# A change to a kernel

A Trainium2 kernel in raw Bass. Each change is traced through the code before it is run; then its result is given, and at the end why.

## The inputs

The reference program's inputs, by name, type and shape:

~~~text
L0_attn_resid: float32 [4, 1024, 256]
L0_attn_norm_w: float32 [256]
L0_attn_skip_w: float32 [512, 256]
L0_attn_in_w: float32 [512, 256]
L0_attn_conv_w: float32 [512, 4]
L0_attn_conv_b: float32 [512]
L0_attn_wd1: float32 [128, 512]
L0_attn_wd2: float32 [512, 128]
L0_attn_wd2_b: float32 [512]
L0_attn_wB: float32 [16, 512]
L0_attn_wC: float32 [16, 512]
L0_attn_A_log: float32 [512, 16]
L0_attn_W_D: float32 [512]
L0_attn_out_w: float32 [256, 512]
L0_ffn_Wr: float32 [256, 8]
L0_ffn_W1: float32 [8, 256, 512]
L0_ffn_V1: float32 [8, 256, 512]
L0_ffn_W2: float32 [8, 512, 256]
~~~

## The kernel

This version passes the check below. Parts that the changes do not touch are left out, as marked.

~~~python
import concourse.bass as bass
from concourse import mybir
from contextlib import ExitStack
F32 = mybir.dt.float32
I32 = mybir.dt.int32
ALU = mybir.AluOpType
ACT = mybir.ActivationFunctionType
AX = mybir.AxisListType
P = 128
BATCH, SEQ, D = 4, 1024, 256
E, N, R, TAPS = 512, 16, 128, 4
EXPERTS, FF, TOPK = 8, 512, 2
EPS = 1e-5
TOKENS = BATCH * SEQ
KD, KE = D // P, E // P
CH = 256
SUB = CH // P
CHUNKS = TOKENS // CH
CPB = SEQ // CH
TT = TOKENS // P
JT = TOKENS * TOPK // P + EXPERTS
STAT_VAR, STAT_RMS, STAT_LN, STAT_LOGITS, STAT_MASK, STAT_END = 1, 9, 18, 21, 40, 58
SLOTS = JT * P
WE = KD * FF
assert WE == (FF // P) * D
F_PLACES = [1, 4, 6, 8, 10, 11, 13, 14, 16, 17, 20, 21, 22, 23, 24, 25, 26, 28]
B_PLACES = [(5, ("B1",)), (7, ("B2", 0)), (7, ("CV", 0)), (9, ("B2", 1)), (9, ("CV", 1)), (10, ("X2", 0)),
            (12, ("CV", 2)), (14, ("CV", 3)), (15, ("X2", 1)), (18, ("B3",)), (19, ("B4",)), (20, ("SP",)),
            (21, ("DL",)), (23, ("U",)), (27, ("B5",))]
O_PLACES = [(2, ("O1",)), (3, ("O2", 0)), (5, ("O2", 1)), (12, ("O3", 0)), (15, ("O3", 1))]
LAST_O = 15
FIRST_FFN, LAST_FFN = 2, 14
TPC = JT // (LAST_FFN - FIRST_FFN)
assert TPC * 3 == len(F_PLACES)
def pieces(c):
    at = [[] for _ in range(2 * N)]
    if c >= 1:
        for k, piece in O_PLACES:
            at[k].append(piece + (c - 1,) if len(piece) > 1 else (piece[0], 0, c - 1))
    if c + 1 < CHUNKS:
        for k, piece in B_PLACES:
            at[k].append(piece + (c + 1,) if len(piece) > 1 else (piece[0], 0, c + 1))
    if c == 0:
        for i in range(TT // 2 + 1):
# ... lines 45 to 61 left out
        first = len(F_PLACES) - 2
# ... lines 63 to 67 left out
def prologue():
    return [(p + (0,) if len(p) > 1 else (p[0], 0, 0)) for _, p in B_PLACES]
def epilogue():
    return [(p + (CHUNKS - 1,) if len(p) > 1 else (p[0], 0, CHUNKS - 1)) for _, p in O_PLACES] + \
        [("S", TT - 2), ("S", TT - 1)]
def ahead(t):
    if t == 0 or t == TT - SUB:
        return [t, t + 1]
    return [] if t + 1 in (TT - SUB, TT) else [t + 1]
def banks_of(piece):
    kind = piece[0]
# ... lines 79 to 96 left out
    def walk(piece):
        for b in banks_of(piece):
            uses[b, piece] = count[b]
            count[b] += 1
    for piece in order:
# ... lines 102 to 107 left out
    for piece in epilogue():
        walk(piece)
    return uses, begins
def mamba_moe(nc, x, norm_w, skip_wT, in_wT, conv_w, conv_b, wd1T, wd2T, wd2_b, wBCT, A_log, W_D, out_wT,
              Wr, W1, V1, W2, ident, tri, cst, out):
    USES, BEGINS = count_uses()
    ctx = ExitStack()
    with ctx:
        def sb(name, shape, dt=F32):
            return ctx.enter_context(nc.sbuf_tensor(name, shape, dt))
        def sem(name):
            return ctx.enter_context(nc.semaphore(name))
        xbuf = nc.dram_tensor("xbuf", (SLOTS, D), F32, kind="Internal").ap()
        ybuf = nc.dram_tensor("ybuf", (SLOTS, D), F32, kind="Internal").ap()
        mbuf = nc.dram_tensor("mbuf", (TOKENS, D), F32, kind="Internal").ap()
# ... lines 123 to 125 left out
        v1 = sb("v1", [P, EXPERTS * WE])
        w2 = sb("w2", [P, EXPERTS * WE])
# ... lines 128 to 134 left out
        cw = sb("cw", [P, KE, TAPS])
        cb = sb("cb", [P, KE])
        db = sb("db", [P, KE])
        Am = sb("Am", [P, KE, N])
        WD = sb("WD", [P, KE])
# ... lines 140 to 142 left out
        st6 = sb("st6", [P, 2, 6])
        mv = sb("mv", [P, TT, 2])
        sq = sb("sq", [P, TT])
        ta = sb("ta", [P, TT])
        rstd = sb("rstd", [P, TT])
        nmr = sb("nmr", [P, TT])
        s2 = sb("s2", [P, TT])
        nm2 = sb("nm2", [P, TT])
        r1 = sb("r1", [P, TT])
# ... lines 152 to 155 left out
        te = sb("te", [1, JT], I32)
        xch = sb("xch", [P, 2, SUB, D])
        rnT = sb("rnT", [P, 2, KD, CH])
        xin = sb("xin", [P, KE, TAPS - 1 + CH])
        xc = sb("xc", [P, KE, CH])
# ... lines 161 to 168 left out
        BC = sb("BC", [P, 2, SUB, 2 * N])
# ... lines 170 to 175 left out
        xT = sb("xT", [P, 2, KD, P])
# ... lines 177 to 179 left out
        gT = sb("gT", [P, FF])
        mst = sb("mst", [P, 2, D])
        xall = w1[:, :].rearrange("p (t d) -> p t d", t=TT)
# ... lines 183 to 186 left out
        bps = [ctx.enter_context(nc.psum_tensor(f"bps{i}", [P, 512], F32)) for i in range(2)]
        hps = [ctx.enter_context(nc.psum_tensor(f"hps{i}", [P, 512], F32)) for i in range(2)]
        bank = {b: ctx.enter_context(nc.psum_tensor(f"bank{b}", [P, 512], F32)) for b in "HVXG"}
        ld_small = sem("ld_small")
        ld_x = [sem(f"ld_x{i}") for i in range(4)]
        bst = sem("bst")
        ones_set = sem("ones_set")
        ld_w = sem("ld_w")
        ld_xch = [sem("ld_xch0"), sem("ld_xch1")]
        zero_set = sem("zero_set")
        zeroed = sem("zeroed")
        wprep = sem("wprep")
        aprep = sem("aprep")
        stat = sem("stat")
        sact = sem("sact")
        full = {b: sem("full_" + b) for b in "HVXG"}
        free = {b: sem("free_" + b) for b in "HVXG"}
        z_done = sem("z_done")
        halo = sem("halo")
        conv = sem("conv")
        cvs = sem("cvs")
        tqb = sem("tqb")
        x2r = sem("x2r")
        dtr = sem("dtr")
        spx = sem("spx")
        dlt = sem("dlt")
        uu = sem("uu")
        tqo = sem("tqo")
# ... lines 215 to 238 left out
        sbuf_m = [tok[:, 2, :], tok[:, 3, :]]
        def at_least(eng, s, value):
            if value > 0:
                eng.wait_ge(s, value)
        def wait_full(eng, b, piece):
            at_least(eng, full[b], USES[b, piece] + 1)
        def wait_free(eng, b, piece):
            at_least(eng, free[b], USES[b, piece])
        def wait_taken(eng, b, piece):
            at_least(eng, free[b], USES[b, piece] + 1)
        NSMALL = 18
        @block.sync
        def _(sp):
            for t in range(0, TT, 8):
                sp.dma_start(xall[:, t:t + 8, :], x_rows[t * P:(t + 8) * P, :].rearrange("(t p) d -> p t d", p=P)).then_inc(ld_x[t // 8], 16)
            def load_chunk(c):
                if c >= 2:
                    wait_full(sp, "G", ("B1", 0, c - 2))
                sp.dma_start(xch[:, c % 2, :, :], x_rows[c * CH:(c + 1) * CH, :].rearrange("(s p) d -> p s d", p=P)).then_inc(ld_xch[c % 2], 16)
            def load_tile(j):
                if j >= 2:
                    wait_full(sp, "X", ("FB", j - 3))
                sp.dma_start(tok[:, j % 2, :], xbuf[j * P:(j + 1) * P, :]).then_inc(ld_xs[j % 2], 16)
            def do(piece):
                kind = piece[0]
                if kind == "B1" and piece[2] + 1 < CHUNKS:
                    load_chunk(piece[2] + 1)
                elif kind == "O3":
                    s, c = piece[1], piece[2]
                    wait_taken(sp, "HV"[s], piece)
                    t = SUB * c + s
                    sp.dma_start(mbuf[t * P:(t + 1) * P, :], mst[:, s, :]).then_inc(m_out[s], 16)
                elif kind == "D" and piece[1] == TT // 2 - 1:
                    sp.wait_ge(xn_r, 2 * TT)
                    sp.dma_start(w1[:, :].rearrange("p (e k f) -> p e k f", e=EXPERTS, k=KD), W1.rearrange("e (k p) f -> p e k f", p=P)).then_inc(ld_w, 16)
                elif kind == "RB":
                    sp.wait_ge(stat, STAT_END)
                    sp.dma_start(v1[:, :].rearrange("p (e k f) -> p e k f", e=EXPERTS, k=KD), V1.rearrange("e (k p) f -> p e k f", p=P)).then_inc(ld_w, 16)
                    sp.dma_start(w2[:, :].rearrange("p (e k f) -> p e k f", e=EXPERTS, k=FF // P), W2.rearrange("e (k p) f -> p e k f", p=P)).then_inc(ld_w, 16)
                elif kind == "FB" and piece[1] == -1:
                    for i in range(4):
                        sp.wait_ge(disp[i], 16 * 2 * TT // 4)
                    load_tile(0)
                    load_tile(1)
                elif kind == "FA" and piece[1] + 2 < JT:
                    load_tile(piece[1] + 2)
                elif kind == "FC" and piece[1] > 0:
                    j = piece[1] - 1
                    wait_taken(sp, "X", piece)
                    sp.dma_start(ybuf[j * P:(j + 1) * P, :], tok[:, 2 + j % 2, :]).then_inc(y_out[j % 2], 16)
                elif kind == "S":
                    t = piece[1]
                    if t == 0:
                        for k in range(2):
                            sp.wait_ge(y_out[k], 16 * JT // 2)
                    for tn in ahead(t):
                        i = tn % 2
                        sp.wait_ge(m_out[i], 16 * (tn // 2 + 1))
                        at_least(sp, o_out[i], 16 * (tn // 2))
                        sp.dma_start(sbuf_x[i], x_rows[tn * P:(tn + 1) * P, :]).then_inc(ld_s[i], 16)
                        sp.dma_start(sbuf_m[i], mbuf[tn * P:(tn + 1) * P, :]).then_inc(ld_s[i], 16)
                    sp.wait_ge(sums, 3 * (t + 1))
                    sp.dma_start(out_rows[t * P:(t + 1) * P, :], sbuf_m[t % 2]).then_inc(o_out[t % 2], 16)
            load_chunk(0)
            for piece in prologue():
                do(piece)
            for c in range(CHUNKS):
                for place in pieces(c):
                    for piece in place:
                        do(piece)
            for piece in epilogue():
                do(piece)
            for i in range(2):
                sp.wait_ge(o_out[i], 16 * TT // 2)
                sp.wait_ge(m_out[i], 16 * TT // 2)
                sp.wait_ge(y_out[i], 16 * JT // 2)
        @block.scalar
        def _(act):
            for dst, src in [
                (idn[:, :], ident), (trim, tri), (csts, cst),
                (inw[:, :, :], in_wT.rearrange("(k p) e -> p k e", p=P)),
# ... lines 320 to 325 left out
                (wrt[:, :, :], Wr.rearrange("(k p) e -> p k e", p=P)),
                (cw[:, :, :], conv_w.rearrange("(k p) w -> p k w", p=P)),
                (cb[:, :], conv_b),
                (db[:, :], wd2_b),
                (Am[:, :, :], A_log.rearrange("(k p) n -> p k n", p=P)),
                (WD[:, :], W_D),
                (nw[:, :], norm_w),
            ]:
                act.dma_start(dst, src).then_inc(ld_small, 16)
            act.wait_ge(zero_set, 2)
            act.dma_start(xbuf.rearrange("(p a) d -> p a d", p=P),
                          gT[:, 0:D].unsqueeze(1).to_broadcast([P, JT, D])).then_inc(zeroed, 16)
            act.wait_ge(ld_small, 16 * (NSMALL - 1))
            nc.scalar.activation(Am[:, :, :], Am[:, :, :], ACT.Exp).then_inc(aprep, 1)
            act.wait_ge(stat, STAT_VAR)
            nc.scalar.activation(sq[:, :], ta[:, :], ACT.Sqrt).then_inc(sact, 1)
            act.wait_ge(stat, STAT_RMS)
            nc.scalar.activation(sq[:, :], ta[:, :], ACT.Sqrt).then_inc(sact, 1)
            act.wait_ge(stat, STAT_LN)
            act.wait_ge(wprep, 6)
            def exps(u):
                c, n = divmod(u, N)
                if n == 0:
                    act.wait_ge(dlt, c + 1)
                for e in range(KE):
                    at_least(act, s_scan, 4 * (u - 2) + e + 1)
                    nc.scalar.activation(aexp[:, u % 2, e, :], delta[:, c % 2, e, :], ACT.Exp,
                                         scale=Am[:, e, n:n + 1]).then_inc(s_a, 1)
            def do(piece):
                kind = piece[0]
                if kind == "B1":
                    c = piece[2]
                    act.wait_ge(ld_xch[c % 2], 16 * (c // 2 + 1))
                    for s in range(SUB):
                        t = SUB * c + s
                        nc.scalar.activation(xch[:, c % 2, s, :], xch[:, c % 2, s, :], ACT.Identity,
                                             bias=nm2[:, t:t + 1], scale=s2[:, t:t + 1]).then_inc(z_done, 1)
                    wait_full(act, "G", piece)
                    if c >= 2:
# ... lines 365 to 369 left out
                elif kind == "B2":
# ... lines 371 to 373 left out
                    if q == 0:
                        if c % CPB == 0:
                            src = edge[:, :, :]
                        else:
                            src = xin[:, :, CH:CH + TAPS - 1]
                        nc.scalar.activation(xin[:, :, 0:TAPS - 1], src, ACT.Copy).then_inc(halo, 1)
                    act.wait_ge(halo, c + 1)
                    wait_full(act, b, piece)
                    nc.scalar.activation(xin[:, 2 * q:2 * q + 2, TAPS - 1:], bank[b][:, :].rearrange("p (k t) -> p k t", k=2),
                                         ACT.Copy).then_inc(free[b], 1)
                elif kind == "X2":
                    q, c = piece[1], piece[2]
                    act.wait_ge(conv, KE * c + 2 * q + 2)
                    at_least(act, x2r, 2 * c + q)
                    nc.scalar.activation(tqB[:, :, :], xc[:, 2 * q:2 * q + 2, :], ACT.Tanh, scale=0.5).then_inc(tqb, 1)
                elif kind == "B3":
                    c = piece[2]
# ... lines 391 to 432 left out
                elif kind == "O3":
# ... lines 434 to 437 left out
                    at_least(act, m_out[s], 16 * c)
                    nc.scalar.activation(mst[:, s, :], bank[b][:, 0:D], ACT.Identity, bias=nmr[:, t:t + 1]).then_inc(free[b], 1)
                elif kind == "R":
                    i = piece[1]
                    if i < TT // 2:
                        if i >= 2:
                            wait_full(act, "V", ("R", i - 2))
                        for t in (2 * i, 2 * i + 1):
                            nc.scalar.activation(tok[:, t % 4, :], xall[:, t, :], ACT.Identity, bias=nmr[:, t:t + 1],
                                                 scale=rstd[:, t:t + 1]).then_inc(xn_r, 1)
                        for k, t in enumerate((2 * i, 2 * i + 1)):
                            wait_full(act, "HV"[k], piece)
# ... lines 450 to 452 left out
                elif kind == "RA":
                    act.wait_ge(stat, STAT_LOGITS)
                    nc.scalar.activation(rt[:, 1], rt[:, 0], ACT.Exp).then_inc(sact, 1)
                elif kind == "D":
                    for t in (2 * piece[1], 2 * piece[1] + 1):
# ... lines 458 to 461 left out
                        nc.scalar.activation(tok[:, t % 4, :], xall[:, t, :], ACT.Identity, bias=nmr[:, t:t + 1],
                                             scale=rstd[:, t:t + 1]).then_inc(xn_r, 1)
                elif kind == "FA":
                    j = piece[1]
# ... lines 466 to 470 left out
                    if j > 0:
                        if j > 1:
                            wait_full(act, "X", ("FC", j - 1))
                        nc.scalar.activation(gT[:, :], bank["G"][:, :], ACT.Copy).then_inc(free["G"], 1)
                elif kind == "FB":
                    j = piece[1]
                    if j >= 0:
                        wait_full(act, "V", piece)
                        at_least(act, s_g, j)
                        nc.scalar.activation(vs[:, :], bank["V"][:, :], ACT.Copy).then_inc(free["V"], 1)
                    if j + 1 < JT:
                        wait_full(act, "X", piece)
                        if j < 0:
                            act.wait_ge(lgt, TT)
                        nc.scalar.activation(xT[:, (j + 1) % 2, :, :], bank["X"][:, 0:D].rearrange("p (k t) -> p k t", k=KD),
                                             ACT.Copy).then_inc(free["X"], 1)
                elif kind == "FC" and piece[1] > 0:
                    j = piece[1] - 1
                    wait_full(act, "X", piece)
                    if j < 2:
                        act.wait_ge(disp[2 + j % 2], 16 * 2 * TT // 4)
                    else:
                        act.wait_ge(y_out[j % 2], 16 * (j // 2))
                    nc.scalar.activation(tok[:, 2 + j % 2, :], bank["X"][:, 0:D], ACT.Copy).then_inc(free["X"], 1)
            for piece in prologue():
                do(piece)
            exps(0)
            for c in range(CHUNKS):
                at = pieces(c)
                for n in range(N):
                    if N * c + n + 1 < N * CHUNKS:
                        exps(N * c + n + 1)
# ... lines 503 to 507 left out
        def _(pool):
            nc.gpsimd.memset(gT[:, :], 0.0).then_inc(zero_set, 1)
            nc.gpsimd.memset(edge[:, :, :], 0.0).then_inc(zero_set, 1)
            pool.wait_ge(ld_small, 16 * (NSMALL - 1))
            for w, k in ((wd1[:, :, :], 0.5), (wbc[:, :, 0:N], 0.25), (wbc[:, :, N:2 * N], 0.5), (WD[:, :], 0.5),
                         (outw[:, :, :], 0.5)):
                nc.gpsimd.tensor_scalar(w, w, k, 1.0, ALU.mult, ALU.mult).then_inc(wprep, 1)
            pool.wait_ge(aprep, 1)
            nc.gpsimd.tensor_scalar(Am[:, :, :], Am[:, :, :], -1.0, 1.0, ALU.mult, ALU.mult).then_inc(wprep, 1)
            pool.wait_ge(wprep, 6)
            def products(u):
                c, n = divmod(u, N)
                if n == 0:
                    wait_taken(pool, "V", ("B5", 0, c))
                at_least(pool, s_bT, 2 * (u - 1))
                for s in range(SUB):
                    nc.gpsimd.tensor_scalar(ub[:, u % 2, s, :], uT[:, c % 2, s, :], BC[:, c % 2, s, n:n + 1], 1.0,
                                            ALU.mult, ALU.mult).then_inc(s_ub, 1)
            def do(piece):
                kind = piece[0]
                if kind == "CV":
                    e, c = piece[1], piece[2]
                    b = "G" if e < 2 else "V"
                    wait_taken(pool, b, ("B2", e // 2, c))
                    if c >= 1:
                        wait_full(pool, "V", ("B5", 0, c - 1))
                    first = 6 * (KE * c + e)
                    def product(dst, w, add):
                        return nc.gpsimd.tensor_scalar(dst, xin[:, e, w:w + CH], cw[:, e, w:w + 1], add,
                                                       ALU.mult, ALU.mult if w else ALU.add)
                    product(xc[:, e, :], 0, cb[:, e:e + 1]).then_inc(cvs, 1)
                    product(tap[:, 0, :], 1, 1.0).then_inc(cvs, 1)
                    product(tap[:, 1, :], 2, 1.0).then_inc(cvs, 1)
                    pool.wait_ge(cvs, first + 3)
                    nc.gpsimd.tensor_tensor(xc[:, e, :], xc[:, e, :], tap[:, 0, :], ALU.add).then_inc(cvs, 1)
                    pool.wait_ge(cvs, first + 4)
                    product(tap[:, 0, :], 3, 1.0).then_inc(cvs, 1)
                    nc.gpsimd.tensor_tensor(xc[:, e, :], xc[:, e, :], tap[:, 1, :], ALU.add).then_inc(cvs, 1)
                    pool.wait_ge(cvs, first + 6)
                    nc.gpsimd.tensor_tensor(xc[:, e, :], xc[:, e, :], tap[:, 0, :], ALU.add).then_inc(conv, 1)
                    pool.wait_ge(conv, KE * c + e + 1)
                elif kind == "DL":
                    c = piece[2]
                    pool.wait_ge(spx, 6 * c + 6)
                    wait_taken(pool, "V", ("B4", 0, c))
                    nc.gpsimd.tensor_tensor(delta[:, c % 2, :, :], delta[:, c % 2, :, :], y1[:, :, :], ALU.add).then_inc(dlt, 1)
                elif kind == "U":
                    c = piece[2]
                    pool.wait_ge(dlt, c + 1)
                    pool.wait_ge(x2r, 2 * c + 2)
                    nc.gpsimd.tensor_tensor(xc[:, :, :], delta[:, c % 2, :, :], x2[:, c % 2, :, :], ALU.mult).then_inc(uu, 1)
                elif kind == "O2":
                    q, c = piece[1], piece[2]
                    wait_taken(pool, "G", piece)
                    wait_taken(pool, "HV"[q], ("O1", 0, c))
                    nc.gpsimd.tensor_tensor(y1[:, 2 * q:2 * q + 2, :], y1[:, 2 * q:2 * q + 2, :], tqO[:, :, :],
                                            ALU.mult).then_inc(gate, 1)
                elif kind == "D":
                    if piece[1] == 0:
                        pool.wait_ge(zeroed, 16)
                        pool.wait_ge(stat, STAT_END)
                    for t in (2 * piece[1], 2 * piece[1] + 1):
                        pool.wait_ge(xn_r, TT + t + 1)
                        for sl in (sl1, sl2):
                            nc.gpsimd.indirect_dma_start(
                                out=xbuf, out_offset=bass.IndirectOffsetOnAxis(ap=sl[:, t:t + 1], axis=0),
                                in_=tok[:, t % 4, :], in_offset=None).then_inc(disp[t % 4], 16)
                elif kind == "FB" and piece[1] >= 0:
                    j = piece[1]
                    wait_taken(pool, "V", piece)
                    wait_taken(pool, "H", ("FA", j))
                    nc.gpsimd.tensor_tensor(th[:, :], g1[:, :], vs[:, :], ALU.mult).then_inc(s_g, 1)
                elif kind == "S":
                    t = piece[1]
                    if t == 0:
                        for k in range(2):
                            pool.wait_ge(y_out[k], 16 * JT // 2)
                    for tn in ahead(t):
                        at_least(pool, sums, 3 * (tn - 1))
                        for k, sl in enumerate((sl1, sl2)):
                            nc.gpsimd.indirect_dma_start(
                                out=gbuf[tn % 2][:, k * D:(k + 1) * D], out_offset=None, in_=ybuf,
                                in_offset=bass.IndirectOffsetOnAxis(ap=sl[:, tn:tn + 1], axis=0)).then_inc(gat[tn % 2], 16)
            for piece in prologue():
                do(piece)
            products(0)
            for c in range(CHUNKS):
                at = pieces(c)
                for n in range(N):
# ... lines 597 to 599 left out
                    for piece in at[2 * n]:
                        do(piece)
                    pool.wait_ge(s_scan, 4 * u + 4)
                    nc.gpsimd.tensor_copy(carry[:, n, :], hb[:, u % 2, :, CH - 1]).then_inc(s_cc, 1)
                    for piece in at[2 * n + 1]:
# ... lines 605 to 608 left out
        def _(pe):
            pe.wait_ge(ld_small, 16 * (NSMALL - 1))
            pe.wait_ge(wprep, 6)
            def turn_products(u):
                pe.wait_ge(s_ub, 2 * u + 2)
                for q in range(2):
                    at_least(pe, s_scan, 4 * (u - 1) + 2 * q + 2)
                    for s in range(SUB):
                        for i in range(2):
                            e = 2 * q + i
                            mm = pe.transpose(bps[q][:, i * CH + s * P:i * CH + (s + 1) * P],
                                              ub[:, u % 2, s, e * P:(e + 1) * P], idn[:, :])
                    mm.then_inc(s_bT, 1)
            def turn_states(u):
                pe.wait_ge(s_scan, 4 * u + 4)
                for s in range(SUB):
                    at_least(pe, s_acc, 2 * (u - 1) + s + 1)
                    for e in range(KE):
                        mm = pe.transpose(hps[s][:, e * P:(e + 1) * P], hb[:, u % 2, e, s * P:(s + 1) * P], idn[:, :])
                    mm.then_inc(s_hT, 1)
            def do(piece):
# ... lines 630 to 662 left out
                elif kind == "B4":
                    c = piece[2]
                    wait_taken(pe, "G", ("B3", 0, c))
                    for q, b in enumerate("HV"):
                        wait_free(pe, b, piece)
# ... lines 668 to 716 left out
                elif kind == "RP":
                    pe.wait_ge(stat, STAT_MASK)
                    pe.wait_ge(ones_set, 1)
                    for b, w in (("H", trim), ("V", ones)):
                        wait_free(pe, b, piece)
                        pe.matmul(bank[b][:, 0:TT * EXPERTS], w, rt[:, 7].rearrange("p t e -> p (t e)"), start=True, stop=True).then_inc(full[b], 1)
                elif kind == "FA":
                    j = piece[1]
                    if j < JT:
                        if j == 0:
                            pe.wait_ge(ld_w, 48)
                        col = pe.value_load(te[0:1, j:j + 1], min_val=0, max_val=(EXPERTS - 1) * WE)
                        first_col[0] = col
                        wait_taken(pe, "X", ("FB", j - 1))
                        wait_free(pe, "H", piece)
                        for k in range(KD):
                            mm = pe.matmul(bank["H"][:, :], xT[:, j % 2, k, :], w1[:, bass.ds(col + k * FF, FF)],
                                           start=(k == 0), stop=(k == KD - 1))
                        mm.then_inc(full["H"], 1)
                    if j > 0:
                        wait_free(pe, "G", piece)
                        pe.wait_ge(s_g, j)
                        for k in range(FF // P):
                            mm = pe.transpose(bank["G"][:, k * P:(k + 1) * P], th[:, k * P:(k + 1) * P], idn[:, :])
                        mm.then_inc(full["G"], 1)
                elif kind == "FB":
                    j = piece[1]
                    if j >= 0:
                        wait_free(pe, "V", piece)
                        for k in range(KD):
                            mm = pe.matmul(bank["V"][:, :], xT[:, j % 2, k, :], v1[:, bass.ds(first_col[0] + k * FF, FF)],
                                           start=(k == 0), stop=(k == KD - 1))
                        mm.then_inc(full["V"], 1)
                    if j + 1 < JT:
                        if j < 0:
                            pe.wait_ge(lgt, TT)
                        pe.wait_ge(ld_xs[(j + 1) % 2], 16 * ((j + 1) // 2 + 1))
                        wait_free(pe, "X", piece)
                        for k in range(KD):
                            mm = pe.transpose(bank["X"][:, k * P:(k + 1) * P], tok[:, (j + 1) % 2, k * P:(k + 1) * P], idn[:, :])
                        mm.then_inc(full["X"], 1)
                elif kind == "FC" and piece[1] > 0:
                    j = piece[1] - 1
                    col = pe.value_load(te[0:1, j:j + 1], min_val=0, max_val=(EXPERTS - 1) * WE)
                    wait_taken(pe, "G", ("FA", j + 1))
                    wait_free(pe, "X", piece)
                    for k in range(FF // P):
                        mm = pe.matmul(bank["X"][:, 0:D], gT[:, k * P:(k + 1) * P], w2[:, bass.ds(col + k * D, D)],
                                       start=(k == 0), stop=(k == FF // P - 1))
                    mm.then_inc(full["X"], 1)
            first_col = [None]
            for piece in prologue():
                do(piece)
            for c in range(CHUNKS):
                at = pieces(c)
                for n in range(N):
                    u = N * c + n
# ... lines 774 to 784 left out
        def _(dve):
            done = [0]
            def link(ins):
                done[0] += 1
                ins.then_inc(stat, 1)
                dve.wait_ge(stat, done[0])
            v = nc.vector
            v.memset(ones, 1.0).then_inc(ones_set, 1)
            for t in range(TT):
                if t % 8 == 0:
                    dve.wait_ge(ld_x[t // 8], 16)
                if t >= 2:
                    dve.wait_ge(bst, 2 * t - 2)
                v.bn_stats(st6[:, t % 2, :], xall[:, t, :]).then_inc(bst, 1)
                dve.wait_ge(bst, 2 * t + 1)
                v.bn_aggr(mv[:, t, :], st6[:, t % 2, :]).then_inc(bst, 1)
            dve.wait_ge(bst, 2 * TT)
            mean, var = mv[:, :, 0], mv[:, :, 1]
            def inverse_root(dst):
                link(v.reciprocal(dst, sq[:, :]))
                link(v.tensor_tensor(sq[:, :], dst, dst, ALU.mult))
                link(v.tensor_tensor(sq[:, :], sq[:, :], ta[:, :], ALU.mult))
                link(v.tensor_scalar(sq[:, :], sq[:, :], -0.5, 1.5, ALU.mult, ALU.add))
                link(v.tensor_tensor(dst, dst, sq[:, :], ALU.mult))
            link(v.tensor_scalar(ta[:, :], var, EPS, None, ALU.add))
            dve.wait_ge(sact, 1)
            inverse_root(rstd[:, :])
            link(v.tensor_tensor(r1[:, :], rstd[:, :], rstd[:, :], ALU.mult))
            link(v.tensor_tensor(r1[:, :], r1[:, :], var, ALU.mult))
            link(v.tensor_scalar(ta[:, :], r1[:, :], EPS, None, ALU.add))
            assert done[0] == STAT_RMS
            dve.wait_ge(sact, 2)
            inverse_root(s2[:, :])
            link(v.tensor_tensor(s2[:, :], s2[:, :], rstd[:, :], ALU.mult))
            link(v.scalar_tensor_tensor(out=nmr[:, :], in0=mean, scalar=-1.0, in1=rstd[:, :], op0=ALU.mult, op1=ALU.mult))
            link(v.scalar_tensor_tensor(out=nm2[:, :], in0=mean, scalar=-1.0, in1=s2[:, :], op0=ALU.mult, op1=ALU.mult))
            link(v.tensor_scalar(r1[:, :], rstd[:, :], 1.0, None, ALU.add))
            assert done[0] == STAT_LN
            def scans(u):
                c, n = divmod(u, N)
                at_least(dve, s_hT, 2 * (u - 1))
                at_least(dve, s_cc, u - 1)
                for e in range(KE):
                    dve.wait_ge(s_a, 4 * u + e + 1)
                    if e % 2 == 0:
                        dve.wait_ge(s_bT, 2 * u + e // 2 + 1)
                    first = 0.0 if c % CPB == 0 else carry[:, n, e:e + 1]
                    v.tensor_tensor_scan(hb[:, u % 2, e, :], aexp[:, u % 2, e, :], bps[e // 2][:, (e % 2) * CH:(e % 2 + 1) * CH],
                                         first, ALU.mult, ALU.add).then_inc(s_scan, 1)
            def sum_states(u):
                c, n = divmod(u, N)
                if n == 0 and c >= 2:
                    wait_full(dve, "V", ("O1", 0, c - 2))
                for s in range(SUB):
# ... lines 839 to 841 left out
                    if n == 0:
                        ins = v.tensor_scalar(yac[:, c % 2, s, :], hps[s][:, :], scale, None, ALU.mult)
                    else:
                        ins = v.scalar_tensor_tensor(out=yac[:, c % 2, s, :], in0=hps[s][:, :], scalar=scale,
                                                     in1=yac[:, c % 2, s, :], op0=ALU.mult, op1=ALU.add)
                    ins.then_inc(s_acc, 1)
            def router_choice():
                lg, gt, eq, cand, oh1, gt2, oh2, msk = (rt[:, k] for k in range(8))
                small = [rt[:, 8 + k].rearrange("p t e -> p (t e)")[:, 0:TT] for k in range(4)]
                m1, m2, id1, den = small
                wide = lambda a: a.unsqueeze(2).to_broadcast([P, TT, EXPERTS])
                eid = csts[:, 0:TT * EXPERTS].rearrange("p (t e) -> p t e", t=TT)
                dve.wait_ge(lgt, TT)
                link(v.tensor_copy(lg, bank["X"][:, 0:TT * EXPERTS].rearrange("p (t e) -> p t e", t=TT)))
                link(v.tensor_reduce(m1, lg, AX.X, ALU.max))
                link(v.tensor_tensor(lg, lg, wide(m1), ALU.subtract))
                assert done[0] == STAT_LOGITS, done
                dve.wait_ge(sact, 3)
                link(v.tensor_reduce(den, gt, AX.X, ALU.add))
                link(v.reciprocal(den, den))
                link(v.tensor_tensor(gt, gt, wide(den), ALU.mult))
                for src, m, oh in ((gt, m1, oh1), (gt2, m2, oh2)):
                    link(v.tensor_reduce(m, src, AX.X, ALU.min))
                    link(v.tensor_tensor(eq, src, wide(m), ALU.is_equal))
# ... lines 866 to 872 left out
                link(v.tensor_tensor(den, m1, m2, ALU.add))
                link(v.reciprocal(den, den))
                link(v.scalar_tensor_tensor(out=wt1[:, :], in0=m1, scalar=0.5, in1=den, op0=ALU.mult, op1=ALU.mult))
                link(v.scalar_tensor_tensor(out=wt2[:, :], in0=m2, scalar=0.5, in1=den, op0=ALU.mult, op1=ALU.mult))
                link(v.tensor_tensor(msk, oh1, oh2, ALU.add))
                assert done[0] == STAT_MASK, done
            def router_slots():
# ... lines 880 to 887 left out
                v.tensor_copy(tot, bank["V"][:, 0:TT * EXPERTS].rearrange("p (t e) -> p t e", t=TT)).then_inc(free["V"], 1)
# ... lines 889 to 904 left out
                for oh, f, sl in ((oh1, f1, sl1), (oh2, f2, sl2)):
                    link(v.tensor_tensor(tmp, oh, slot, ALU.mult))
                    link(v.tensor_reduce(f, tmp, AX.X, ALU.add))
                    link(v.tensor_copy(sl[:, :], f))
                k = JT * EXPERTS
                big = v1[0:1, 20 * TT * EXPERTS:20 * TT * EXPERTS + k].rearrange("p (j e) -> p j e", e=EXPERTS)
                fl = v1[0:1, 24 * TT * EXPERTS:24 * TT * EXPERTS + JT]
                link(v.tensor_tensor(big, tiles[0:1, :].unsqueeze(2).to_broadcast([1, JT, EXPERTS]),
                                     end[0:1, :].unsqueeze(1).to_broadcast([1, JT, EXPERTS]), ALU.is_ge))
                link(v.tensor_reduce(fl, big, AX.X, ALU.add))
                link(v.tensor_scalar(fl, fl, float(EXPERTS - 1), float(WE), ALU.min, ALU.mult))
                link(v.tensor_copy(te[:, :], fl))
                assert done[0] == STAT_END, done
            def do(piece):
                kind = piece[0]
                if kind == "X2":
                    q, c = piece[1], piece[2]
                    dve.wait_ge(tqb, 2 * c + q + 1)
                    if q == 0 and c >= 2:
                        dve.wait_ge(uu, c - 1)
                    v.scalar_tensor_tensor(out=x2[:, c % 2, 2 * q:2 * q + 2, :], in0=tqB[:, :, :], scalar=1.0,
                                           in1=xc[:, 2 * q:2 * q + 2, :], op0=ALU.add, op1=ALU.mult).then_inc(x2r, 1)
                elif kind == "O1":
                    c = piece[2]
                    if c >= 1:
                        wait_full(dve, "V", ("O3", 1, c - 1))
                    dve.wait_ge(dlt, min(c + 2, CHUNKS))
                    for q, b in enumerate("HV"):
                        wait_full(dve, b, piece)
                        for i in range(2):
                            e = 2 * q + i
                            ins = v.scalar_tensor_tensor(out=y1[:, e, :], in0=x2[:, c % 2, e, :], scalar=WD[:, e:e + 1],
                                                         in1=bank[b][:, i * CH:(i + 1) * CH], op0=ALU.mult, op1=ALU.add)
                        ins.then_inc(free[b], 1)
                elif kind == "O2":
                    q, c = piece[1], piece[2]
                    dve.wait_ge(tqo, 2 * c + q + 1)
                    v.scalar_tensor_tensor(out=tqO[:, :, :], in0=tqO[:, :, :], scalar=1.0,
                                           in1=bank["G"][:, :].rearrange("p (k t) -> p k t", k=2),
                                           op0=ALU.add, op1=ALU.mult).then_inc(free["G"], 1)
                elif kind == "RA":
                    router_choice()
                elif kind == "RB":
                    router_slots()
                elif kind == "FA" and piece[1] < JT:
                    j = piece[1]
                    dve.wait_ge(s_th, j + 1)
                    at_least(dve, s_g, j)
                    v.scalar_tensor_tensor(out=g1[:, :], in0=th[:, :], scalar=1.0, in1=bank["H"][:, :],
                                           op0=ALU.add, op1=ALU.mult).then_inc(free["H"], 1)
                elif kind == "S":
                    t = piece[1]
                    i = t % 2
                    dve.wait_ge(ld_s[i], 32 * (t // 2 + 1))
                    v.scalar_tensor_tensor(out=sbuf_m[i], in0=sbuf_x[i], scalar=r1[:, t:t + 1], in1=sbuf_m[i],
                                           op0=ALU.mult, op1=ALU.add).then_inc(sums, 1)
                    dve.wait_ge(gat[i], 32 * (t // 2 + 1))
                    for k, wt in enumerate((wt1, wt2)):
                        dve.wait_ge(sums, 3 * t + k + 1)
                        v.scalar_tensor_tensor(out=sbuf_m[i], in0=gbuf[i][:, k * D:(k + 1) * D], scalar=wt[:, t:t + 1],
                                               in1=sbuf_m[i], op0=ALU.mult, op1=ALU.add).then_inc(sums, 1)
# ... lines 966 to 982 left out
def kernel(L0_attn_resid, L0_attn_norm_w, L0_attn_skip_w, L0_attn_in_w, L0_attn_conv_w, L0_attn_conv_b, L0_attn_wd1,
# ... lines 984 to 990 left out
    e_index = np.tile(np.arange(EXPERTS, dtype=np.float32), TT)
    table = np.concatenate([e_index, P * np.arange(TT, dtype=np.float32), np.arange(JT, dtype=np.float32)])
    arrays = {
# ... lines 994 to 999 left out
        "cst": np.tile(table, (P, 1)),
# ... lines 1001 to 1003 left out
    args = [nc.dram_tensor(k, w.shape, mybir.dt.from_np(w.dtype), kind="ExternalInput").ap() for k, w in arrays.items()]
    out = nc.dram_tensor("out_0", (BATCH, SEQ, D), F32, kind="ExternalOutput").ap()
# ... lines 1006 to 1009 left out
~~~

## The check

Each version is built for the chip and then run in the instruction-level simulator with its race detector on. The run must end, and the outputs must be finite and agree with the reference within bounds. A version can fail by a data race, a semaphore race, a deadlock, NaN or inf, wrong values, a read of memory that it has not written, or a refusal by the build. The simulator fills memory that was never written with NaN and refuses most reads of bytes that still belong to an earlier tile.

## Change 1, to the kernel above

~~~diff
--- before.py
+++ after.py
@@ -19,7 +19,9 @@
 CPB = SEQ // CH
 TT = TOKENS // P
 JT = TOKENS * TOPK // P + EXPERTS
-STAT_VAR, STAT_RMS, STAT_LN, STAT_LOGITS, STAT_MASK, STAT_END = 1, 9, 18, 21, 40, 58
+GROUPS = ((0, 8), (8, TT))
+STAT_VAR, STAT_RMS, STAT_LN = (1, 19), (9, 27), (18, 36)
+STAT_LOGITS, STAT_MASK, STAT_END = 39, 58, 76
 SLOTS = JT * P
 WE = KD * FF
 assert WE == (FF // P) * D
@@ -29,6 +31,7 @@
             (21, ("DL",)), (23, ("U",)), (27, ("B5",))]
 O_PLACES = [(2, ("O1",)), (3, ("O2", 0)), (5, ("O2", 1)), (12, ("O3", 0)), (15, ("O3", 1))]
 LAST_O = 15
+DVE_CONV = (1, 2)
 FIRST_FFN, LAST_FFN = 2, 14
 TPC = JT // (LAST_FFN - FIRST_FFN)
 assert TPC * 3 == len(F_PLACES)
@@ -205,6 +208,7 @@
         halo = sem("halo")
         conv = sem("conv")
         cvs = sem("cvs")
+        cvd = sem("cvd")
         tqb = sem("tqb")
         x2r = sem("x2r")
         dtr = sem("dtr")
@@ -249,7 +253,7 @@
         NSMALL = 18
         @block.sync
         def _(sp):
-            for t in range(0, TT, 8):
+            def load_quarter(t):
                 sp.dma_start(xall[:, t:t + 8, :], x_rows[t * P:(t + 8) * P, :].rearrange("(t p) d -> p t d", p=P)).then_inc(ld_x[t // 8], 16)
             def load_chunk(c):
                 if c >= 2:
@@ -268,6 +272,11 @@
                     wait_taken(sp, "HV"[s], piece)
                     t = SUB * c + s
                     sp.dma_start(mbuf[t * P:(t + 1) * P, :], mst[:, s, :]).then_inc(m_out[s], 16)
+                elif kind == "R" and piece[1] < 8:
+                    sp.wait_ge(zero_set, 2)
+                    a0, a1 = piece[1] * JT // 8, (piece[1] + 1) * JT // 8
+                    sp.dma_start(xbuf.rearrange("(p a) d -> p a d", p=P)[:, a0:a1, :],
+                                 gT[:, 0:D].unsqueeze(1).to_broadcast([P, a1 - a0, D])).then_inc(zeroed, 16)
                 elif kind == "D" and piece[1] == TT // 2 - 1:
                     sp.wait_ge(xn_r, 2 * TT)
                     sp.dma_start(w1[:, :].rearrange("p (e k f) -> p e k f", e=EXPERTS, k=KD), W1.rearrange("e (k p) f -> p e k f", p=P)).then_inc(ld_w, 16)
@@ -299,7 +308,10 @@
                         sp.dma_start(sbuf_m[i], mbuf[tn * P:(tn + 1) * P, :]).then_inc(ld_s[i], 16)
                     sp.wait_ge(sums, 3 * (t + 1))
                     sp.dma_start(out_rows[t * P:(t + 1) * P, :], sbuf_m[t % 2]).then_inc(o_out[t % 2], 16)
+            load_quarter(0)
             load_chunk(0)
+            for t in range(8, TT, 8):
+                load_quarter(t)
             for piece in prologue():
                 do(piece)
             for c in range(CHUNKS):
@@ -332,16 +344,15 @@
                 (nw[:, :], norm_w),
             ]:
                 act.dma_start(dst, src).then_inc(ld_small, 16)
-            act.wait_ge(zero_set, 2)
-            act.dma_start(xbuf.rearrange("(p a) d -> p a d", p=P),
-                          gT[:, 0:D].unsqueeze(1).to_broadcast([P, JT, D])).then_inc(zeroed, 16)
             act.wait_ge(ld_small, 16 * (NSMALL - 1))
             nc.scalar.activation(Am[:, :, :], Am[:, :, :], ACT.Exp).then_inc(aprep, 1)
-            act.wait_ge(stat, STAT_VAR)
-            nc.scalar.activation(sq[:, :], ta[:, :], ACT.Sqrt).then_inc(sact, 1)
-            act.wait_ge(stat, STAT_RMS)
-            nc.scalar.activation(sq[:, :], ta[:, :], ACT.Sqrt).then_inc(sact, 1)
-            act.wait_ge(stat, STAT_LN)
+            def roots(g):
+                t0, t1 = GROUPS[g]
+                for step in (STAT_VAR, STAT_RMS):
+                    act.wait_ge(stat, step[g])
+                    nc.scalar.activation(sq[:, t0:t1], ta[:, t0:t1], ACT.Sqrt).then_inc(sact, 1)
+                act.wait_ge(stat, STAT_LN[g])
+            roots(0)
             act.wait_ge(wprep, 6)
             def exps(u):
                 c, n = divmod(u, N)
@@ -493,6 +504,8 @@
                         act.wait_ge(y_out[j % 2], 16 * (j // 2))
                     nc.scalar.activation(tok[:, 2 + j % 2, :], bank["X"][:, 0:D], ACT.Copy).then_inc(free["X"], 1)
             for piece in prologue():
+                if piece == ("B3", 0, 0):
+                    roots(1)
                 do(piece)
             exps(0)
             for c in range(CHUNKS):
@@ -525,13 +538,13 @@
                                             ALU.mult, ALU.mult).then_inc(s_ub, 1)
             def do(piece):
                 kind = piece[0]
-                if kind == "CV":
+                if kind == "CV" and piece[2] not in DVE_CONV:
                     e, c = piece[1], piece[2]
                     b = "G" if e < 2 else "V"
                     wait_taken(pool, b, ("B2", e // 2, c))
                     if c >= 1:
                         wait_full(pool, "V", ("B5", 0, c - 1))
-                    first = 6 * (KE * c + e)
+                    first = 6 * (KE * (c - len([k for k in DVE_CONV if k < c])) + e)
                     def product(dst, w, add):
                         return nc.gpsimd.tensor_scalar(dst, xin[:, e, w:w + CH], cw[:, e, w:w + 1], add,
                                                        ALU.mult, ALU.mult if w else ALU.add)
@@ -564,7 +577,7 @@
                                             ALU.mult).then_inc(gate, 1)
                 elif kind == "D":
                     if piece[1] == 0:
-                        pool.wait_ge(zeroed, 16)
+                        pool.wait_ge(zeroed, 16 * 8)
                         pool.wait_ge(stat, STAT_END)
                     for t in (2 * piece[1], 2 * piece[1] + 1):
                         pool.wait_ge(xn_r, TT + t + 1)
@@ -726,7 +739,7 @@
                         if j == 0:
                             pe.wait_ge(ld_w, 48)
                         col = pe.value_load(te[0:1, j:j + 1], min_val=0, max_val=(EXPERTS - 1) * WE)
-                        first_col[0] = col
+                        columns[j] = col
                         wait_taken(pe, "X", ("FB", j - 1))
                         wait_free(pe, "H", piece)
                         for k in range(KD):
@@ -744,7 +757,7 @@
                     if j >= 0:
                         wait_free(pe, "V", piece)
                         for k in range(KD):
-                            mm = pe.matmul(bank["V"][:, :], xT[:, j % 2, k, :], v1[:, bass.ds(first_col[0] + k * FF, FF)],
+                            mm = pe.matmul(bank["V"][:, :], xT[:, j % 2, k, :], v1[:, bass.ds(columns[j] + k * FF, FF)],
                                            start=(k == 0), stop=(k == KD - 1))
                         mm.then_inc(full["V"], 1)
                     if j + 1 < JT:
@@ -757,14 +770,13 @@
                         mm.then_inc(full["X"], 1)
                 elif kind == "FC" and piece[1] > 0:
                     j = piece[1] - 1
-                    col = pe.value_load(te[0:1, j:j + 1], min_val=0, max_val=(EXPERTS - 1) * WE)
                     wait_taken(pe, "G", ("FA", j + 1))
                     wait_free(pe, "X", piece)
                     for k in range(FF // P):
-                        mm = pe.matmul(bank["X"][:, 0:D], gT[:, k * P:(k + 1) * P], w2[:, bass.ds(col + k * D, D)],
+                        mm = pe.matmul(bank["X"][:, 0:D], gT[:, k * P:(k + 1) * P], w2[:, bass.ds(columns[j] + k * D, D)],
                                        start=(k == 0), stop=(k == FF // P - 1))
                     mm.then_inc(full["X"], 1)
-            first_col = [None]
+            columns = {}
             for piece in prologue():
                 do(piece)
             for c in range(CHUNKS):
@@ -790,36 +802,40 @@
                 dve.wait_ge(stat, done[0])
             v = nc.vector
             v.memset(ones, 1.0).then_inc(ones_set, 1)
-            for t in range(TT):
-                if t % 8 == 0:
-                    dve.wait_ge(ld_x[t // 8], 16)
-                if t >= 2:
-                    dve.wait_ge(bst, 2 * t - 2)
-                v.bn_stats(st6[:, t % 2, :], xall[:, t, :]).then_inc(bst, 1)
-                dve.wait_ge(bst, 2 * t + 1)
-                v.bn_aggr(mv[:, t, :], st6[:, t % 2, :]).then_inc(bst, 1)
-            dve.wait_ge(bst, 2 * TT)
-            mean, var = mv[:, :, 0], mv[:, :, 1]
-            def inverse_root(dst):
-                link(v.reciprocal(dst, sq[:, :]))
-                link(v.tensor_tensor(sq[:, :], dst, dst, ALU.mult))
-                link(v.tensor_tensor(sq[:, :], sq[:, :], ta[:, :], ALU.mult))
-                link(v.tensor_scalar(sq[:, :], sq[:, :], -0.5, 1.5, ALU.mult, ALU.add))
-                link(v.tensor_tensor(dst, dst, sq[:, :], ALU.mult))
-            link(v.tensor_scalar(ta[:, :], var, EPS, None, ALU.add))
-            dve.wait_ge(sact, 1)
-            inverse_root(rstd[:, :])
-            link(v.tensor_tensor(r1[:, :], rstd[:, :], rstd[:, :], ALU.mult))
-            link(v.tensor_tensor(r1[:, :], r1[:, :], var, ALU.mult))
-            link(v.tensor_scalar(ta[:, :], r1[:, :], EPS, None, ALU.add))
-            assert done[0] == STAT_RMS
-            dve.wait_ge(sact, 2)
-            inverse_root(s2[:, :])
-            link(v.tensor_tensor(s2[:, :], s2[:, :], rstd[:, :], ALU.mult))
-            link(v.scalar_tensor_tensor(out=nmr[:, :], in0=mean, scalar=-1.0, in1=rstd[:, :], op0=ALU.mult, op1=ALU.mult))
-            link(v.scalar_tensor_tensor(out=nm2[:, :], in0=mean, scalar=-1.0, in1=s2[:, :], op0=ALU.mult, op1=ALU.mult))
-            link(v.tensor_scalar(r1[:, :], rstd[:, :], 1.0, None, ALU.add))
-            assert done[0] == STAT_LN
+            def statistics(g):
+                t0, t1 = GROUPS[g]
+                for t in range(t0, t1):
+                    if t % 8 == 0:
+                        dve.wait_ge(ld_x[t // 8], 16)
+                    at_least(dve, bst, 2 * t - 2)
+                    v.bn_stats(st6[:, t % 2, :], xall[:, t, :]).then_inc(bst, 1)
+                    dve.wait_ge(bst, 2 * t + 1)
+                    v.bn_aggr(mv[:, t, :], st6[:, t % 2, :]).then_inc(bst, 1)
+                dve.wait_ge(bst, 2 * t1)
+                mean, var = mv[:, t0:t1, 0], mv[:, t0:t1, 1]
+                root, under, rs, s, r = (a[:, t0:t1] for a in (sq, ta, rstd, s2, r1))
+                def inverse_root(dst):
+                    link(v.reciprocal(dst, root))
+                    link(v.tensor_tensor(root, dst, dst, ALU.mult))
+                    link(v.tensor_tensor(root, root, under, ALU.mult))
+                    link(v.tensor_scalar(root, root, -0.5, 1.5, ALU.mult, ALU.add))
+                    link(v.tensor_tensor(dst, dst, root, ALU.mult))
+                link(v.tensor_scalar(under, var, EPS, None, ALU.add))
+                dve.wait_ge(sact, 2 * g + 1)
+                inverse_root(rs)
+                link(v.tensor_tensor(r, rs, rs, ALU.mult))
+                link(v.tensor_tensor(r, r, var, ALU.mult))
+                link(v.tensor_scalar(under, r, EPS, None, ALU.add))
+                assert done[0] == STAT_RMS[g]
+                dve.wait_ge(sact, 2 * g + 2)
+                inverse_root(s)
+                link(v.tensor_tensor(s, s, rs, ALU.mult))
+                link(v.scalar_tensor_tensor(out=nmr[:, t0:t1], in0=mean, scalar=-1.0, in1=rs, op0=ALU.mult, op1=ALU.mult))
+                link(v.scalar_tensor_tensor(out=nm2[:, t0:t1], in0=mean, scalar=-1.0, in1=s, op0=ALU.mult, op1=ALU.mult))
+                link(v.tensor_scalar(r, rs, 1.0, None, ALU.add))
+                assert done[0] == STAT_LN[g]
+            statistics(0)
+            statistics(1)
             def scans(u):
                 c, n = divmod(u, N)
                 at_least(dve, s_hT, 2 * (u - 1))
@@ -856,7 +872,7 @@
                 link(v.tensor_reduce(m1, lg, AX.X, ALU.max))
                 link(v.tensor_tensor(lg, lg, wide(m1), ALU.subtract))
                 assert done[0] == STAT_LOGITS, done
-                dve.wait_ge(sact, 3)
+                dve.wait_ge(sact, 5)
                 link(v.tensor_reduce(den, gt, AX.X, ALU.add))
                 link(v.reciprocal(den, den))
                 link(v.tensor_tensor(gt, gt, wide(den), ALU.mult))
@@ -917,7 +933,20 @@
                 assert done[0] == STAT_END, done
             def do(piece):
                 kind = piece[0]
-                if kind == "X2":
+                if kind == "CV" and piece[2] in DVE_CONV:
+                    e, c = piece[1], piece[2]
+                    b = "G" if e < 2 else "V"
+                    wait_taken(dve, b, ("B2", e // 2, c))
+                    if c >= 1:
+                        wait_full(dve, "V", ("B5", 0, c - 1))
+                    first = 3 * (KE * len([k for k in DVE_CONV if k < c]) + e)
+                    v.tensor_scalar(xc[:, e, :], xin[:, e, 0:CH], cw[:, e, 0:1], cb[:, e:e + 1],
+                                    ALU.mult, ALU.add).then_inc(cvd, 1)
+                    for w in range(1, TAPS):
+                        dve.wait_ge(cvd, first + w)
+                        v.scalar_tensor_tensor(out=xc[:, e, :], in0=xin[:, e, w:w + CH], scalar=cw[:, e, w:w + 1],
+                                               in1=xc[:, e, :], op0=ALU.mult, op1=ALU.add).then_inc(cvd if w < TAPS - 1 else conv, 1)
+                elif kind == "X2":
                     q, c = piece[1], piece[2]
                     dve.wait_ge(tqb, 2 * c + q + 1)
                     if q == 0 and c >= 2:
~~~

### Trace

1. The diff in order.
   - Constants: `GROUPS`, paired `STAT_*`, and `DVE_CONV = (1, 2)`.
   - New semaphore `cvd`.
   - sync: the `xall` quarter loads are split around `load_chunk(0)`. The zeroing of `xbuf` moves here as eight DMAs at `R` 0..7, each adding 16 to `zeroed`.
   - scalar: the `zero_set` wait and the zero DMA leave. `roots(g)` works on column slices of `sq`, `ta`. `roots(1)` is called before `("B3", 0, 0)`.
   - gpsimd: `CV` is skipped for chunks 1 and 2, `first` is recounted, and the wait on `zeroed` becomes 128.
   - tensor: `columns[j]` replaces `first_col` and the second `value_load`.
   - vector: `statistics(0)`, `statistics(1)`; the `sact` wait becomes 5; a `CV` branch uses `xin`, `xc`, `cw`, `cb`, `cvd`, `conv`.

2. The `stat` constants. Per group there is 1 link for `under`, which gives 1. Five in `inverse_root` plus three more give 9. Five more plus `s`, `nmr`, `nm2`, `r` give 18. The second group gives 19, 27, 36. The old distance from 18 to 21, 40, 58 becomes 36 to 39, 58, 76. All constants agree.

3. Quarter loads. `statistics(0)` covers tiles 0..7 and waits `ld_x[0]`. `statistics(1)` covers 8..31 and waits at t = 8, 16, 24. At t=0 and t=1, `at_least` sees -2 and 0 and emits nothing. At t=8 it waits `bst` 14, and group 0 has already waited 16. Each `ld_x` has one DMA. This closes.

4. Does scalar lose the guard for `edge`, which `B2` reads at c=0? The removed `act.wait_ge(zero_set, 2)` covered it directly. What remains is `act.wait_ge(wprep, 6)`. The memset of `edge` precedes all six `wprep` instructions on gpsimd. The Trainium skill's GPSIMD Engine Reference says each core starts its share of N+1 only after finishing its share of N, and completion needs all eight cores. Six completions therefore imply that the memset has finished.

5. The zeroing DMAs. sync waits `zero_set` 2 before reading `gT`. JT = 4096*2/128 + 8 = 72, so each takes 9 of the 72 columns: 0..9, 9..18, up to 63..72. Together they cover everything. gpsimd waits for the full total of 128 before the first scatter. Placement of the `R` pieces is partly left out; the printed `range(TT // 2 + 1)` starts them in chunk 0. No partial count is waited on.

6. `roots` against `statistics`, as two queues.
   Scalar after `roots(0)` (`sact` = 2) walks the prologue in `B_PLACES` order for chunk 0: B1, B2 0, CV 0, B2 1, CV 1, X2 0, CV 2, CV 3, X2 1, B3, and so on. `if piece == ("B3", 0, 0): roots(1)` therefore runs only after `("X2", 1, 0)` has been issued.
   Vector calls `statistics(0)` and then `statistics(1)` back to back, before `do` is even defined. No piece runs on vector before `statistics(1)` ends.
   Does any prologue piece on scalar before B3 need vector?

7. The pieces one by one on scalar.
   - B1(0): needs `nm2`, `s2` of tiles 0 and 1, in group 0, covered by `STAT_LN[0]` = 18.
   - B2: waits on banks filled by tensor.
   - X2(0, 0): `act.wait_ge(conv, KE * c + 2 * q + 2)` is 2, which gpsimd supplies because chunk 0 is not in `DVE_CONV`. `at_least(act, x2r, 2 * c + q)` has value 0 and emits no wait.
   - X2(1, 0): `conv` 4 comes from gpsimd. `at_least(act, x2r, 1)` emits `wait_ge(x2r, 1)`.

   The printed increment of `x2r` is in the vector branch `X2`: `.then_inc(x2r, 1)`, reached by vector's `do(("X2", 0, 0))`.

8. Vector at that moment. In `statistics(1)`, after the `under` link (`stat` = 19), comes `dve.wait_ge(sact, 2 * g + 1)`, which is 3. `sact` stands at 2. The third increment is the first Sqrt inside `roots(1)`; the only increment outside `roots` is RA's Exp, which comes later still on scalar. Scalar waits `x2r` ≥ 1, vector waits `sact` ≥ 3, and each supply lies behind the other's wait in program order. Both are in-order instruction streams, so no schedule lets either through.

9. Could the old version have had the same ring? There, both Sqrt waits stood on scalar before the prologue, so vector finished its statistics without needing any piece. The ring is new. Could left-out lines raise `x2r` or `sact` earlier? The printed branches account for one `x2r` per X2, matching the waits `2*c + q` and `2*c + 2`, and `sact` 5 at RA matches two per group plus the Exp. No earlier supplier fits those counts.

10. The remaining places, briefly: `cvd`. For c=1, e=0, `first` = 0. The tensor_scalar gives 1, w=1 waits 1 and gives 2, w=2 waits 2 and gives 3, and w=3 waits 3 and raises `conv`. At c=2, e=3, `first` is 3*(4+3) = 21, matching seven earlier slices of three. gpsimd at c=3 has `first` = 6*4 = 24 after chunk 0's 24 increments. Both counts hold.

11. `conv` now has two incrementing engines. gpsimd's first `CV` of chunk 3 waits for scalar's B2(0, 3), which follows scalar's X2(1, 2) with its wait `conv` ≥ 12. Vector's chunk 1 follows X2(1, 0) with `conv` ≥ 4 in the same way. The hand-overs are ordered. Overwriting `xc` waits on `B5` of the previous chunk, as on gpsimd.

12. `columns[j]`: FA j stores it, FB j reads it, and FC j+1 reads it as `columns[j]` with its own index reduced by one. At the last trip FC 72 reads `columns[71]`, stored by FA 71. Every key exists when read.

13. Weighing. The ring of steps 6 to 8 is certain on every schedule and lies in the prologue, before the first scan and before any moved convolution runs. Nothing else found is a fault. The forecast is a hang: scalar stops at `x2r` ≥ 1 and vector at `sact` ≥ 3.

Verdict before the run: it deadlocks (chance of passing: 3 in 100).

### Result

The version deadlocked.

~~~text
DeadlockException: Deadlock detected!
simulate(): machine quiescent with 52 timeline(s) still parked — deadlock:
  core 0 I-19625: parked on SemWait { wait: SyncWait { sync_type: semaphore, id: 115, ant_name: Some("sact"), wait_mode: sem_ge_imm, wait_value: Some(3), wait_reg: None }, receive_overhead_ns: 7 }
  core 0 I-4922: parked on SemWait { wait: SyncWait { sync_type: semaphore, id: 132, ant_name: Some("spx"), wait_mode: sem_ge_imm, wait_value: Some(6), wait_reg: None }, receive_overhead_ns: 8 }
  core 0 I-703: parked on SemWait { wait: SyncWait { sync_type: semaphore, id: 130, ant_name: Some("x2r"), wait_mode: sem_ge_imm, wait_value: Some(1), wait_reg: None }, receive_overhead_ns: 8 }
[cut]
~~~

## Trying a fix

Steps 6 to 8 found it. I-19625, parked on `sact` 3, is vector in `statistics(1)`; I-703, parked on `x2r` 1, is scalar in `("X2", 1, 0)`, ahead of `roots(1)`. `spx` 6 is gpsimd's `DL`, starved behind them. `roots(1)` must precede the `x2r` wait; the list is cut.

~~~diff
--- before.py
+++ after.py
@@ -505,5 +505,5 @@
                     nc.scalar.activation(tok[:, 2 + j % 2, :], bank["X"][:, 0:D], ACT.Copy).then_inc(free["X"], 1)
             for piece in prologue():
-                if piece == ("B3", 0, 0):
+                if piece == ("X2", 1, 0):
                     roots(1)
                 do(piece)
~~~

Before `("X2", 1, 0)`, the printed scalar pieces wait on nothing that vector's `do` supplies. `roots(1)` therefore raises `sact` to 3 and 4, vector finishes `statistics(1)` and runs `("X2", 0, 0)`, and `x2r` reaches 1. Totals of `sact` and `stat` stay unchanged. The remaining risk is a second fault hidden by the early stop: the convolutions on vector, the shared `conv`, or the moved zeroing DMAs. Their printed counts agree, so it weighs little. Chance of passing: 86 in 100.

The patched version passed the check.

The run confirms that the deadlock is gone and that no later fault hid behind it in the simulator; the patched version was not run on a chip. The patch cures the fault. It gives up no overlap: `("X2", 1, 0)` on scalar waits for `x2r` 1, which vector raises only after `statistics(1)`, so it could never run beside group 1's statistics. Calling `roots(1)` right after `roots(0)` would also break the ring, with less overlap. That `DL` starves rests on left-out `spx` lines.

## Why change 1 failed

The rule comes from the code's own waits: two in-order streams hang when each one's supply lies behind the other's wait in program order. Before the change, both Sqrt steps stood on scalar ahead of the prologue, so vector finished its statistics without needing any piece. A chip would hang as well, since the same semaphore waits never become true.

The trace in hindsight. The forecast of a deadlock was right, and steps 6 to 8 decided it. Recounted and holding: the `stat` totals 36, 39, 58 and 76, the 72 columns in eight DMAs of 9, `cvd` first 21 at chunk 2, and `cvs` first 24 at chunk 3. Steps 5, 9 and 12 lean partly on left-out lines: the exact placing of the `R` and FFN pieces, and other possible suppliers of `sact` or `x2r`. The pass of the patched version settles in the simulator the doubts on `zeroed`, `edge`, `conv` and `columns`, since it keeps those lines unchanged. The trace did not mention the parked `spx` wait, likely a consequence.

To carry over. When a change moves one engine's increments later into its piece list, list each wait which that engine meets before them, and check that none is supplied, directly or through other engines, only behind a wait for those increments.
